# A change to a kernel

A Trainium2 kernel in raw Bass. Each change is traced through the code before it is run; then its result is given, and at the end why.

## The inputs

From the reference program:

~~~python
kernel_name = 'mk_metaformer_d1_conv_nchw256_r4_eb007f'
~~~

The reference program's inputs, by name, type and shape:

~~~text
x: float32 [2, 64, 16, 16]
L0_conv_w_qk: float32 [128, 64]
L0_conv_g_qk: float32 [128]
L0_conv_b_qk: float32 [128]
L0_conv_m_qk: float32 [128]
L0_conv_v_qk: float32 [128]
L0_conv_w_v: float32 [64, 64]
L0_conv_g_v: float32 [64]
L0_conv_b_v: float32 [64]
L0_conv_m_v: float32 [64]
L0_conv_v_v: float32 [64]
L0_conv_w_p: float32 [64, 64]
L0_conv_g_p: float32 [64]
L0_conv_b_p: float32 [64]
L0_conv_m_p: float32 [64]
L0_conv_v_p: float32 [64]
L0_ffn_Wr: float32 [64, 8]
L0_ffn_br: float32 [8]
L0_ffn_ln_g: float32 [8, 64]
L0_ffn_ln_b: float32 [8, 64]
L0_ffn_W1: float32 [8, 64, 256]
L0_ffn_b1: float32 [8, 256]
L0_ffn_W2: float32 [8, 256, 64]
L0_ffn_b2: float32 [8, 64]
~~~

## The kernel

This version passes the check below. Parts that the changes do not touch are left out, as marked.

~~~python
from contextlib import ExitStack
import numpy as np
import concourse.bass as bass
from concourse import mybir
F32 = mybir.dt.float32
F32R = mybir.dt.float32r
BF16 = mybir.dt.bfloat16
U32 = mybir.dt.uint32
ALU = mybir.AluOpType
ACT = mybir.ActivationFunctionType
AX = mybir.AxisListType
P = 128
B, C, N = 2, 64, 256
HEADS, HD = 8, 8
AREAS = 4
T = N // AREAS
HALVES = 2
NH = N // HALVES
AH = AREAS // HALVES
HP = HEADS // 2
E, HID = 8, 256
CH = E * HID // P
CE = HID // P
EP = E // 2
# ... lines 25 to 28 left out
MEAN_D = IDENT + P
HMASK = MEAN_D + 1
IOTA = HMASK + HEADS
QSCALE = IOTA + E
FOLD = QSCALE + 8
BMASK = FOLD + C
NCONST = BMASK + B
# ... lines 36 to 47 stand in the diff
def bias_col(p, k, i):
    return (p * CE + k) * 2 + i
def metaformer(nc, x_split, x_double, consts, params, wqkv, wproj, w1, w2, out):
    ctx = ExitStack()
    with ctx:
        def sb(name, shape, dt=F32):
            return ctx.enter_context(nc.sbuf_tensor(name, shape, dt))
        def sem(name):
            return ctx.enter_context(nc.semaphore(name))
        xs = sb("xs", [P, N + P + B])
        xd = sb("xd", [P, B, N])
# ... lines 59 to 65 stand in the diff
        w2s = sb("w2s", [P, CH, C])
        warm = sb("warm", [P, P], BF16)
        neghalf = sb("neghalf", [P, 4])
        xc = sb("xc", [P, N])
        sq = sb("sq", [P, N])
        vare = sb("vare", [P, HALVES, B])
        rstd = sb("rstd", [P, HALVES, B])
        xn = sb("xn", [P, N])
        ks = sb("ks", [P, N])
        qs = sb("qs", [P, N])
        kr = sb("kr", [P, N])
# ... lines 77 to 83 stand in the diff
        bnst0 = sb("bnst0", [P, 8])
        bnms = sb("bnms", [P, 4])
        bnst = sb("bnst", [P, 8])
        ptot = sb("ptot", [P, 1])
        cpt = sb("cpt", [P, 1])
        rowmax = sb("rowmax", [P, 2, HEADS])
        sdif = sb("sdif", [P, 2, HEADS, T])
        prob = sb("prob", [P, 2, HEADS * T])
        rsum = sb("rsum", [P, AREAS, HEADS])
        rz = sb("rz", [P, AREAS, HEADS])
# ... lines 94 to 97 left out
        xc2 = sb("xc2", [P, HALVES, B, NH])
        sq2 = sb("sq2", [P, HALVES, B, NH])
        var2 = sb("var2", [P, HALVES, 2, B])
        rstd2 = sb("rstd2", [P, HALVES, 2, B])
        xn2 = sb("xn2", [P, HALVES, B * NH])
        lgs = sb("lgs", [P, HALVES, B, E])
        lg = sb("lg", [P, HALVES, B, E])
        top = sb("top", [P, HALVES, B, 8])
        topi = sb("topi", [P, HALVES, B, 8], U32)
        dif = sb("dif", [P, HALVES, B])
# ... lines 108 to 120 stand in the diff
        XC = [bank[7], bank[6]]
        VARB = [bank[5], bank[4]]
        RB = [bank[3], bank[2]]
        QP = [bank[0], bank[4]]
# ... lines 125 to 163 stand in the diff
            sp.dma_start(xs[:, :], x_split).then_inc(l_xs, 16)
            sp.dma_start(par[:, :], params).then_inc(l_par, 16)
            sp.dma_start(wq[:, :, :], wqkv).then_inc(l_wq, 16)
            sp.dma_start(cst[:, :], consts).then_inc(l_cst, 16)
            sp.dma_start(wp[:, :], wproj).then_inc(l_wp, 16)
            sp.dma_start(w1s[:, :], w1).then_inc(l_w1, 16)
# ... lines 170 to 175 stand in the diff
        @block.gpsimd
        def _(pool):
# ... lines 178 to 184 stand in the diff
                pool.wait_ge(v_bn, 1)
                pool.tensor_tensor(bnr[:, :], bnv[:, :], neghalf[:, :], ALU.pow)\
                    .then_inc(g_bnr, 1)
            def norm1(f):
# ... lines 189 to 209 stand in the diff
                                   neghalf[:, 0:B], ALU.pow).then_inc(g_rstd2, 1)
            def k_masked(a):
                pool.wait_ge(l_cst, 16)
                pool.wait_ge(a_kaff, 1)
                pool.tensor_tensor(
# ... lines 215 to 247 stand in the diff
                act.wait_ge(g_warm, 1)
                act.activation(tiny[:, :], warm[:, 0:1], ACT.Exp)
            def squares1(f):
                act.wait_ge(p_xc, f + 1)
# ... lines 252 to 254 left out
            def k_out(f):
                act.wait_ge(p_k, f + 1)
                act.wait_ge(v_bn, 5)
                act.activation(ks[:, f * NH:(f + 1) * NH], KP[f][:, 0:NH], ACT.Copy, scale=bnst[:, 1:2])\
                    .then_inc(a_ks, 1)
            def q_out(f):
                act.wait_ge(p_q, f + 1)
                act.wait_ge(v_bn, 5)
                act.activation(qs[:, f * NH:(f + 1) * NH], QP[f][:, 0:NH], ACT.Copy, scale=bnst[:, 0:1])\
                    .then_inc(a_qs, 1)
            def k_shifted():
# ... lines 266 to 283 stand in the diff
                        a = AH * f + i
                        act.activation(vblk[rows, HP * a:HP * (a + 1), cols],
                                       VP[f][i * T:(i + 1) * T, 0:P].rearrange("p (a c) -> p a c", c=32)[:, :, cols],
                                       ACT.Copy).then_inc(a_v, 1)
            def exp(a):
                act.wait_ge(v_sub, a + 1)
                if a >= 2:
                    act.wait_ge(p_t, a - 1)
# ... lines 292 to 294 left out
            def turned(a):
                act.wait_ge(p_t, a + 1)
                if a >= 2:
                    act.wait_ge(p_o, a - 1)
                act.activation(probT[:, a % 2].rearrange("p h i -> p (h i)"), PT[a % 2][:, :],
                               ACT.Copy).then_inc(a_pt, 1)
            def inverse_sums(f):
                act.wait_ge(p_rz, f + 1)
                act.wait_ge(p_o, AH * (f + 1))
                act.activation(rzs[:, f, :], OT[f][:, AH * P:2 * AH * P], ACT.Copy,
                               scale=bnst[:, 2:3]).then_inc(a_rzs, 1)
# ... lines 306 to 312 stand in the diff
                    act.activation(wps[:, b].rearrange("p k o -> p (k o)"), MISC[:, 0:2 * P], ACT.Copy,
                                   scale=cst[:, BMASK + b:BMASK + b + 1]).then_inc(a_wps, 1)
            def squares2(f):
                act.wait_ge(p_xc2, f + 1)
                act.wait_ge(v_ptot, 2)
                act.activation(sq2[:, f].rearrange("p b n -> p (b n)"), XC2[f][:, 0:B * NH],
                               ACT.Square, bias=cpt[:, 0:1]).then_inc(a_sq2, 1)
            def tanh(f):
                act.wait_ge(v_top, 5 * f + 5)
# ... lines 322 to 337 stand in the diff
                               bias=cpt[:, 0:1]).then_inc(xc2_ready, 1)
            def gelu_table():
                act.activation(tiny[:, :], warm[:, 0:1], ACT.Gelu)
            exp_table()
            squares1(0)
# ... lines 343 to 349 stand in the diff
            v_blocks(0)
# ... lines 351 to 357 stand in the diff
            turned(1)
            inverse_sums(0)
            exp(2)
            squares2(0)
            centred2(0)
            turned(2)
            exp(3)
            turned(3)
            gelu_table()
            inverse_sums(1)
            tanh(0)
            gelu(0, 0)
            centred2(1)
            squares2(1)
            gelu(0, 1)
            gelu(0, 2)
            tanh(1)
            gelu(0, 3)
            gelu(1, 0)
            gelu(1, 1)
            gelu(1, 2)
            gelu(1, 3)
        @block.vector
        def _(dve):
            def bn_variance():
                dve.wait_ge(l_par, 16)
                dve.tensor_scalar(bnv[:, :], par[:, VAR:VAR + 4], EPS_BN, None, ALU.add).then_inc(v_bn, 1)
            def bn_scale():
                dve.wait_ge(g_bnr, 1)
# ... lines 387 to 401 left out
            def centred1(f):
                dve.wait_ge(p_xc, f + 1)
                if f == 0:
                    dve.wait_ge(a_sq, 1)
                dve.tensor_copy(xc[:, f * NH:(f + 1) * NH], XC[f][:, 0:NH]).then_inc(v_xc, 1)
            def variance1(f):
                dve.wait_ge(p_var, f + 1)
                dve.tensor_scalar(vare[:, f, :], VARB[f][:, 0:B], EPS_C, None, ALU.add)\
                    .then_inc(v_vare, 1)
            def normed1(f):
                dve.wait_ge(p_rb, f + 1)
                dve.wait_ge(v_xc, 2)
                dve.tensor_tensor(xn[:, f * NH:(f + 1) * NH], xc[:, f * NH:(f + 1) * NH],
                                  RB[f][:, 0:NH], ALU.mult).then_inc(v_xn, 1)
            def k_scaled(f):
                dve.wait_ge(a_ks, f + 1)
                dve.wait_ge(p_rb, f + 1)
                dve.tensor_tensor(kr[:, f * NH:(f + 1) * NH], ks[:, f * NH:(f + 1) * NH], RB[f][:, 0:NH],
                                  ALU.mult).then_inc(v_kr, 1)
            def q_scaled(f):
                dve.wait_ge(a_qs, f + 1)
                dve.wait_ge(p_rb, f + 1)
                dve.tensor_tensor(qr[:, f * NH:(f + 1) * NH], qs[:, f * NH:(f + 1) * NH], RB[f][:, 0:NH],
                                  ALU.mult).then_inc(v_qr, 1)
            def k_masked(a):
                dve.wait_ge(v_kr, a // AH + 1)
                dve.scalar_tensor_tensor(
                    out=kmask[:, a], in0=kr[:, None, a * T:(a + 1) * T].broadcast_to((P, HEADS, T)),
                    scalar=bnst[:, 5:6], in1=cst[:, HMASK:HMASK + HEADS, None].broadcast_to((P, HEADS, T)),
                    op0=ALU.add, op1=ALU.mult).then_inc(v_kmask, 1)
# ... lines 432 to 442 left out
            def prob_sum(a):
                dve.wait_ge(a_p, a + 1)
                dve.tensor_reduce(rsum[:, a, :], prob[:, a % 2, :].rearrange("p (h j) -> p h j", h=HEADS),
                                  AX.X, ALU.add).then_inc(v_sum, 1)
            def prob_inverse(f):
                areas = slice(AH * f, AH * (f + 1))
                dve.wait_ge(v_sum, AH * (f + 1))
                dve.reciprocal(rz[:, areas, :], rsum[:, areas, :]).then_inc(v_rz, 1)
            def prob_spread(f):
                areas = slice(AH * f, AH * (f + 1))
                dve.wait_ge(v_rz, f + 1)
                dve.tensor_copy(rzw[:, areas].rearrange("p a h r -> p (a h) r"),
                                rz[:, areas, :].rearrange("p a h -> p (a h)")[:, :, None]
                                .broadcast_to((P, AH * HEADS, P // HEADS))).then_inc(rzw_ready, 1)
            def normalise(f):
                dve.wait_ge(p_o, AH * (f + 1))
                dve.wait_ge(a_rzs, f + 1)
                dve.tensor_tensor(on[:, f].rearrange("p a b i -> p (a b i)"), OT[f][:, 0:AH * P],
                                  rzs[:, f, :], ALU.mult).then_inc(v_on, 1)
            def variance2(f):
                dve.wait_ge(p_var2, f + 1)
                dve.tensor_scalar(var2[:, f, 0, :], ROUT[f][:, AT[f]:AT[f] + B], 1.0 + EPS_T, EPS_T * EPS_T,
                                  ALU.mult, ALU.add).then_inc(v_var2, 1)
                dve.tensor_scalar(var2[:, f, 1, :], ROUT[f][:, AT[f]:AT[f] + B], EPS_T, None, ALU.add)\
                    .then_inc(v_var2, 1)
            def normed2(f):
                dve.wait_ge(p_rb2, f + 1)
                dve.wait_ge(xc2_ready, f + 1)
                dve.tensor_tensor(xn2[:, f, :], xc2[:, f].rearrange("p b n -> p (b n)"),
                                  XC2[f][:, 0:B * NH], ALU.mult).then_inc(v_xn2, 1)
            def router1(f):
                dve.wait_ge(p_lg, f + 1)
                dve.wait_ge(g_rstd2, 2 * f + 2)
                dve.tensor_tensor(lgs[:, f], ROUT[f][:, AT[f] + 64:AT[f] + 64 + B * E]
                                  .rearrange("p (b e) -> p b e", b=B),
                                  rstd2[:, f, 1, :, None].broadcast_to((P, B, E)), ALU.mult)\
                    .then_inc(v_lg, 1)
            def router2(f):
                dve.wait_ge(v_lg, 2 * f + 1)
                dve.tensor_tensor(lg[:, f], lgs[:, f], par[:, None, BR:BR + E].broadcast_to((P, B, E)),
                                  ALU.add).then_inc(v_lg, 1)
            def router3(f):
                dve.wait_ge(v_lg, 2 * f + 2)
                for b in range(B):
                    dve.max(top[:, f, b, :], lg[:, f, b, :]).then_inc(v_top, 1)
            def router4(f):
                dve.wait_ge(v_top, 5 * f + 2)
                for b in range(B):
                    dve.max_index(topi[:, f, b, :], top[:, f, b, :], lg[:, f, b, :]).then_inc(v_top, 1)
                dve.tensor_tensor(dif[:, f, :], top[:, f, :, 0], top[:, f, :, 1], ALU.subtract)\
                    .then_inc(v_top, 1)
            def router5(f):
                dve.wait_ge(v_top, 5 * f + 5)
                for i in range(2):
# ... lines 497 to 541 stand in the diff
                    .then_inc(v_ptot, 1)
                dve.tensor_copy(cpt[:, :], MISC[:, 386:387]).then_inc(v_ptot, 1)
            bn_variance()
            centred1(1)
# ... lines 546 to 568 left out
            prob_spread(0)
            score_max(2)
            score_sub(2)
            normalise(0)
# ... lines 573 to 582 stand in the diff
            router2(0)
# ... lines 584 to 629 stand in the diff
                pe.wait_ge(g_warm, 1)
                for _ in range(WARM):
                    fill(bank[0])
            def fill_later():
# ... lines 634 to 636 left out
                fill(bank[3])
            def centre1(f):
                pe.wait_ge(l_xs, 16)
                pe.matmul(XC[f][:, 0:NH], xs[:, CENTER:CENTER + P], xs[:, f * NH:(f + 1) * NH],
                          start=True, stop=True).then_inc(p_xc, 1)
            def var1_rows(f):
                pe.wait_ge(a_sq, f + 1)
                pe.matmul(VARB[f][:, 0:B], sq[:, f * NH:(f + 1) * NH], xs[:, MEAN_B:MEAN_B + B],
                          start=True, stop=True).then_inc(p_var, 1)
            def spread1(f):
                pe.wait_ge(l_cst, 16)
                pe.wait_ge(g_rstd, f + 1)
                for b in range(B):
                    mm = pe.matmul(RB[f][b * C:(b + 1) * C, 0:NH], rstd[:, f, b:b + 1].broadcast_to((P, C)),
                                   ident, start=True, stop=True)
                mm.then_inc(p_rb, 1)
            def project_k(f):
# ... lines 654 to 657 left out
                pe.matmul(KP[f][:, 0:NH], wq[:, 1, :], xc[:, f * NH:(f + 1) * NH], start=True, stop=True)\
                    .then_inc(p_k, 1)
            def project_q(f):
# ... lines 661 to 664 left out
                pe.matmul(QP[f][:, 0:NH], wq[:, 0, :], xc[:, f * NH:(f + 1) * NH], start=True, stop=True)\
                    .then_inc(p_q, 1)
            def project_v(f):
                pe.wait_ge(l_wq, 16)
                pe.wait_ge(v_xn, f + 1)
                pe.wait_ge(v_xc, 2)
                pe.wait_ge(a_sq, 2)
# ... lines 672 to 687 stand in the diff
                    pe.wait_ge(v_xn, a + 1)
                    pe.wait_ge(v_kr, a + 1)
                    pe.wait_ge(v_qr, a + 1)
                else:
                    pe.wait_ge(a_pt, a - 1)
                for h in range(HP):
                    mm = pe.transpose(PT[a % 2][:, h * P:(h + 1) * P], prob[:, a % 2, h * P:(h + 1) * P], ident)
                mm.then_inc(p_t, 1)
            def attend(a):
                f, i = a // AH, a % AH
                pe.wait_ge(a_pt, a + 1)
# ... lines 699 to 706 stand in the diff
                mm.then_inc(p_o, 1)
            def inverse_rows(f):
                pe.wait_ge(rzw_ready, f + 1)
# ... lines 710 to 716 stand in the diff
                mm.then_inc(p_rz, 1)
            def scale_wp():
                pe.wait_ge(wpr_ready, 1)
                pe.wait_ge(l_cst, 16)
                pe.wait_ge(a_v, 2 * AH)
                pe.matmul(MISC[:, 0:P], wpr[:, :], xs[0:C, None, CENTER:CENTER + C].broadcast_to((C, 2, C)),
                          start=True, stop=True)
                pe.matmul(MISC[:, P:2 * P], wpr[:, :], cst[0:C, None, FOLD:FOLD + C].broadcast_to((C, 2, C)),
                          start=True, stop=True).then_inc(p_wps, 1)
            def shift_of_v():
# ... lines 727 to 730 left out
                pe.matmul(MISC[:, 386:387], xs[:, CENTER:CENTER + P], bnst[:, 7:8], start=False, stop=True)\
                    .then_inc(p_pt, 1)
            def centre_residual(f):
# ... lines 734 to 736 left out
                else:
                    pe.wait_ge(a_v, 2 * AH * HALVES)
                pe.matmul(XC2[f][:, 0:B * NH], xs[:, CENTER:CENTER + P],
                          xd[:, :, f * NH:(f + 1) * NH], start=True, stop=False)
            def centre_projected(f):
                pe.wait_ge(a_wps, 2)
                pe.wait_ge(v_on, f + 1)
                for b in range(B):
                    mm = pe.matmul(XC2[f][:, b * NH:(b + 1) * NH], wps[:, b, 0, :], on[:, f, :, b, :],
                                   start=False, stop=(b == B - 1))
                mm.then_inc(p_xc2, 1)
            def var2_rows(f):
# ... lines 749 to 751 left out
                for b in range(B):
                    mm = pe.matmul(ROUT[f][:, AT[f] + b:AT[f] + b + 1], sq2[:, f, b, :], cst[:, MEAN_D:MEAN_D + 1],
                                   start=True, stop=True)
                mm.then_inc(p_var2, 1)
            def spread2(f):
                pe.wait_ge(g_rstd2, 2 * f + 1)
                pe.wait_ge(xc2_ready, f + 1)
                if f == 1:
                    pe.wait_ge(v_lg, 3)
                for b in range(B):
                    mm = pe.transpose(XC2[f][:, b * NH:(b + 1) * NH],
                                      rstd2[:, f, 0, b:b + 1].broadcast_to((P, P)), ident)
                mm.then_inc(p_rb2, 1)
            def logits(f):
                pe.wait_ge(xc2_ready, f + 1)
                pe.wait_ge(v_var2, 2 * f + 2)
                for b in range(B):
# ... lines 769 to 794 stand in the diff
                if n == 1:
                    pe.wait_ge(a_pt, AREAS)
                for k in range(CE):
# ... lines 798 to 844 stand in the diff
            fill(bank[2])
            var1_rows(0)
            var1_rows(1)
# ... lines 848 to 852 left out
            fill(bank[2])
            fill(bank[2])
            fill(bank[2])
            spread1(1)
            scores(0)
            scores(1)
            project_v(0)
# ... lines 860 to 878 stand in the diff
            turn(2)
            var2_rows(0)
            logits(0)
            spread2(0)
            turn(3)
            hidden(0, 0)
            attend(2)
            attend(3)
            inverse_rows(1)
# ... lines 888 to 919 stand in the diff
    first = np.zeros((P, P + B), np.float32)
    first[:, 0:P] = np.eye(P) - same / C
    first[:, P:P + B] = (row[:, None] // C == np.arange(B)) / C
    c = np.zeros((P, NCONST), np.float32)
# ... lines 924 to 930 stand in the diff
    c[:, BMASK:BMASK + B] = (row[:, None] // HD) % B == np.arange(B)
    return first, c
def kernel(**inputs):
    import concourse.bacc as bacc
    from concourse.bass_utils import run_bass_kernel_spmd
    a = {k.replace("L0_", ""): np.asarray(v) for k, v in inputs.items()}
    x = a["x"].reshape(B, C, N)
    split = lambda v: np.tile(v, 2)
    head = lambda v: np.repeat(v.reshape(HEADS, 1, HD), B, 1).reshape(P)
    par = np.zeros((P, NPAR), np.float32)
    for col, kind in ((GAMMA, "g"), (BETA, "b"), (MEAN, "m"), (VAR, "v")):
        qk = a[f"conv_{kind}_qk"]
        par[:, col] = split(qk[:C])
        par[:, col + 1] = split(qk[C:])
        par[:, col + 2] = head(a[f"conv_{kind}_v"])
# ... lines 946 to 954 stand in the diff
    wqkv = np.zeros((B, C, 3, P), np.float32)
    wv = np.zeros((B, C, HEADS, B, HD), np.float32)
    for b in range(B):
        wqkv[b, :, 0, b * C:(b + 1) * C] = a["conv_w_qk"][:C].T
# ... lines 959 to 964 stand in the diff
        "x_double": np.tile(x.transpose(1, 0, 2), (2, 1, 1)),
# ... lines 966 to 972 stand in the diff
    arrays = {k: np.ascontiguousarray(v) for k, v in arrays.items()}
    nc = bacc.Bacc("TRN2", target_bir_lowering=False, num_devices=1)
    aps = [nc.dram_tensor(k, v.shape, F32, kind="ExternalInput").ap() for k, v in arrays.items()]
    out = nc.dram_tensor("out", (P, N), F32, kind="ExternalOutput").ap()
    metaformer(nc, *aps, out)
    r = run_bass_kernel_spmd(nc, [arrays], core_ids=[0])
    got = np.asarray(r.results[0]["out"])
    return got.reshape(a["x"].shape)
~~~

## The check

Each version is built for the chip and then run in the instruction-level simulator with its race detector on. The run must end, and the outputs must be finite and agree with the reference within bounds. A version can fail by a data race, a semaphore race, a deadlock, NaN or inf, wrong values, a read of memory that it has not written, or a refusal by the build. The simulator fills memory that was never written with NaN and refuses most reads of bytes that still belong to an earlier tile.

## Change 1, to the kernel above

~~~diff
--- before.py
+++ after.py
@@ -36,12 +36,10 @@
 GAMMA, BETA, MEAN, VAR = 0, 4, 8, 12
 LNG = 16
 LNB = LNG + EP
-B2 = LNB + E
-B1 = B2 + EP
+B1 = LNB + EP
 BR = B1 + CH
 WR = BR + E
 NPAR = WR + E
-G_RING = 4
 WARM = 6
 def chunk(p, k, i):
     return (p + i * EP) * CE + k
@@ -59,7 +57,7 @@
         cst = sb("cst", [P, NCONST])
         par = sb("par", [P, NPAR])
         wq = sb("wq", [P, 3, P])
-        wp = sb("wp", [C, P])
+        wp = sb("wp", [C, P + C])
         wpr = sb("wpr", [C, P])
         wps = sb("wps", [P, B, 2, P])
         w1s = sb("w1s", [P, EP * HID])
@@ -77,7 +75,7 @@
         qr = sb("qr", [P, N])
         kaff = sb("kaff", [P, AH, T])
         kmask = sb("kmask", [P, AREAS, HEADS, T])
-        qblk = sb("qblk", [P, AREAS, B, T])
+        qaff = sb("qaff", [P, N])
         vblk = sb("vblk", [P, AREAS * HP, 32])
         bnv = sb("bnv", [P, 4])
         bnr = sb("bnr", [P, 4])
@@ -108,13 +106,12 @@
         th = sb("th", [P, HALVES, B])
         g12 = sb("g12", [P, HALVES, 2, B])
         eq = sb("eq", [P, HALVES, 2, B, E])
-        gate = sb("gate", [P, HALVES, B, E, C])
-        gateT = sb("gateT", [P, HALVES, EP, B * NH])
-        w1g = sb("w1g", [P, EP * HID])
-        cb = sb("cb", [P, CH])
-        hg = sb("hg", [P, G_RING, CE, 2, B * NH])
-        yg = sb("yg", [P, HALVES, EP, B * NH])
-        acc = sb("acc", [P, HALVES, 3, B * NH])
+        eqs = sb("eqs", [P, HALVES, 2, B, E])
+        gate = sb("gate", [P, HALVES, 2, B, E])
+        gsm = sb("gsm", [E, HALVES, B * NH])
+        gates = sb("gates", [P, HALVES, EP, 2, B * NH])
+        xe = sb("xe", [P, HALVES, EP, B * NH])
+        hg = sb("hg", [P, HALVES * EP, CE, 2, B * NH])
         res = sb("res", [P, HALVES, NH])
         tiny = sb("tiny", [P, 1])
         bank = [ctx.enter_context(nc.psum_tensor(f"bank{i}", [P, 512], F32)) for i in range(8)]
@@ -125,39 +122,37 @@
         KP = [bank[1], bank[5]]
         VP = [bank[7], bank[6]]
         S = [bank[0], bank[1]]
-        BIAS = bank[5][:, 0:CH]
         PT = [bank[3], bank[2]]
         OT = [bank[4], bank[5]]
         MISC = bank[7]
         XC2 = [bank[7], bank[6]]
         ROUT = [bank[4], bank[6]]
         AT = [0, 2 * P]
-        GATE = bank[7]
+        GATE = [bank[7], bank[7]]
         H = [[bank[0], bank[1]], [bank[2], bank[3]]]
-        Y = [bank[4], bank[5]]
-        FIN = [bank[6], bank[7]]
+        FIN = [bank[4], bank[5]]
         ident = cst[:, IDENT:IDENT + P]
         (l_xs, l_cst, l_par, l_wq, l_wp, l_xd, l_w1, l_w2) = (
             sem("l_" + n) for n in ("xs", "cst", "par", "wq", "wp", "xd", "w1", "w2"))
         stored = sem("stored")
-        (p_xc, p_var, p_rb, p_q, p_k, p_v, p_pt, p_s, p_t, p_o, p_rz, p_cb, p_wps, p_xc2, p_var2,
-         p_rb2, p_lg, p_gate, p_h, p_y, p_fin) = (sem("p_" + n) for n in (
-            "xc", "var", "rb", "q", "k", "v", "ptot", "s", "t", "o", "rz", "cb", "wps", "xc2",
-            "var2", "rb2", "lg", "gate", "h", "y", "fin"))
+        (p_xc, p_var, p_rb, p_q, p_k, p_v, p_pt, p_s, p_t, p_o, p_rz, p_wps, p_xc2, p_var2,
+         p_rb2, p_lg, p_gate, p_h, p_fin) = (sem("p_" + n) for n in (
+            "xc", "var", "rb", "q", "k", "v", "ptot", "s", "t", "o", "rz", "wps", "xc2",
+            "var2", "rb2", "lg", "gate", "h", "fin"))
         (a_sq, a_ks, a_qs, a_kaff, a_q, a_v, a_wps, a_p, a_pt, a_rzs, a_sq2, a_th, a_g) = (sem("a_" + n) for n in (
             "sq", "ks", "qs", "kaff", "q", "v", "wps", "prob", "probT", "rzs", "sq2", "tanh", "gelu"))
         (v_xc, v_vare, v_xn, v_bn, v_kr, v_qr, v_kmask, v_ptot, v_max, v_sub, v_sum, v_rz, v_on, v_var2,
-         v_xn2, v_lg, v_top, v_g12, v_eq, v_cb, v_yg, v_res) = (
+         v_xn2, v_lg, v_top, v_eq, v_eqs, v_gate, v_gsm, v_res) = (
             sem("v_" + n) for n in (
                 "xc", "vare", "xn", "bn", "kr", "qr", "kmask", "ptot", "max", "sub", "sum", "rz", "on",
-                "var2", "xn2", "lg", "top", "g12", "eq", "cb", "yg", "res"))
+                "var2", "xn2", "lg", "top", "eq", "eqs", "gate", "gsm", "res"))
         (xc2_ready, wpr_ready, rzw_ready) = (sem(n) for n in ("xc2_ready", "wpr_ready", "rzw_ready"))
-        gate_spread = [sem(f"gate_spread{i}") for i in range(2)]
-        pairs_added = [sem(f"pairs_added{f}") for f in range(HALVES)]
-        gate_turned = [sem(f"gate_turned{i}") for i in range(2)]
-        (g_warm, g_neg, g_zero, g_rstd, g_bnr, g_kmask, g_w1g, g_rstd2) = (
+        xe_ready = [sem(f"xe_ready{n}") for n in range(HALVES * EP)]
+        gate_landed = [sem(f"gate_landed{n}") for n in range(HALVES * EP)]
+        gated = [[sem(f"gated{n}_{k}") for k in range(CE)] for n in range(HALVES * EP)]
+        (g_warm, g_neg, g_zero, g_rstd, g_bnr, g_kmask, g_rstd2) = (
             sem("g_" + n) for n in (
-                "warm", "neg", "zero", "rstd", "bnr", "kmask", "w1g", "rstd2"))
+                "warm", "neg", "zero", "rstd", "bnr", "kmask", "rstd2"))
         block = ctx.enter_context(nc.Block())
         @block.sync
         def _(sp):
@@ -170,6 +165,13 @@
             sp.dma_start(xd[:, :, :], x_double).then_inc(l_xd, 16)
             sp.dma_start(w2s[:, :, :], w2).then_inc(l_w2, 16)
             for f in range(HALVES):
+                sp.wait_ge(v_gsm, f + 1)
+                for p in range(EP):
+                    for i in range(2):
+                        e = p + i * EP
+                        sp.dma_start(gates[:, f, p, i, :], gsm[e:e + 1, f, :].broadcast_to((P, B * NH)))\
+                            .then_inc(gate_landed[f * EP + p], 16)
+            for f in range(HALVES):
                 sp.wait_ge(v_res, f + 1)
                 sp.dma_start(out[:, f * NH:(f + 1) * NH], res[:, f, :]).then_inc(stored, 16)
             sp.wait_ge(stored, 16 * HALVES)
@@ -178,7 +180,6 @@
             def zeros():
                 pool.memset(warm[:, :], 0.0).then_inc(g_warm, 1)
                 pool.memset(neghalf[:, :], -0.5).then_inc(g_neg, 1)
-                pool.memset(qblk[:, :, :, :], 0.0).then_inc(g_zero, 1)
                 pool.memset(vblk[:, :, :], 0.0).then_inc(g_zero, 1)
             def bn_inverse():
                 pool.wait_ge(g_neg, 1)
@@ -189,21 +190,6 @@
                 pool.wait_ge(v_vare, f + 1)
                 pool.tensor_tensor(rstd[:, f], vare[:, f], neghalf[:, 0:B], ALU.pow)\
                     .then_inc(g_rstd, 1)
-            def w1_scaled(p):
-                if p == 0:
-                    pool.wait_ge(l_par, 16)
-                    pool.wait_ge(l_w1, 16)
-                cols = slice(p * HID, (p + 1) * HID)
-                pool.tensor_scalar(w1g[:, cols], w1s[:, cols], par[:, LNG + p:LNG + p + 1], 1.0,
-                                   ALU.mult, ALU.mult).then_inc(g_w1g, 1)
-            def gates_spread(f, i):
-                pool.wait_ge(v_eq, 4 * f + 4)
-                experts = slice(i * E // 2, (i + 1) * E // 2)
-                shape = (P, B, E // 2, C)
-                pool.tensor_tensor(gate[:, f, :, experts, :],
-                                   eq[:, f, 0, :, experts, None].broadcast_to(shape),
-                                   eq[:, f, 1, :, experts, None].broadcast_to(shape), ALU.add)\
-                    .then_inc(gate_spread[i], 1)
             def norm2(f, i):
                 pool.wait_ge(v_var2, 2 * f + i + 1)
                 pool.tensor_tensor(rstd2[:, f, i], var2[:, f, i],
@@ -215,33 +201,33 @@
                     kmask[:, a], kaff[:, None, a - AH, :].broadcast_to((P, HEADS, T)),
                     cst[:, HMASK:HMASK + HEADS, None].broadcast_to((P, HEADS, T)), ALU.mult)\
                     .then_inc(g_kmask, 1)
-            def added(f, i):
-                pool.wait_ge(v_yg, f * EP + i + 2)
-                if i > 0:
-                    pool.wait_ge(pairs_added[f], i)
-                pool.tensor_tensor(acc[:, f, i, :], acc[:, f, i - 1, :] if i else yg[:, f, 0, :], yg[:, f, i + 1, :],
-                                  ALU.add).then_inc(pairs_added[f], 1)
+            def expert_input(f, p):
+                pool.wait_ge(v_xn2, f + 1)
+                pool.tensor_scalar(xe[:, f, p, :], xn2[:, f, :], par[:, LNG + p:LNG + p + 1],
+                                   par[:, LNB + p:LNB + p + 1], ALU.mult, ALU.add)\
+                    .then_inc(xe_ready[f * EP + p], 1)
+            def hidden_gated(f, p, k):
+                n = f * EP + p
+                pool.wait_ge(gate_landed[n], 32)
+                pool.wait_ge(a_g, 2 * CE * n + 2 * (k + 1))
+                pool.tensor_tensor(hg[:, n, k], hg[:, n, k], gates[:, f, p], ALU.mult).then_inc(gated[n][k], 1)
             zeros()
             bn_inverse()
             norm1(0)
             norm1(1)
-            w1_scaled(0)
-            w1_scaled(1)
             k_masked(2)
             k_masked(3)
-            w1_scaled(2)
-            w1_scaled(3)
             norm2(0, 0)
             norm2(0, 1)
-            gates_spread(0, 0)
-            gates_spread(0, 1)
             norm2(1, 0)
             norm2(1, 1)
-            gates_spread(1, 0)
-            gates_spread(1, 1)
-            added(0, 0)
-            added(0, 1)
-            added(0, 2)
+            hidden_gated(0, 0, 1)
+            hidden_gated(0, 1, 1)
+            hidden_gated(0, 2, 1)
+            hidden_gated(0, 3, 1)
+            hidden_gated(1, 0, 1)
+            hidden_gated(1, 1, 1)
+            hidden_gated(1, 2, 1)
         @block.scalar
         def _(act):
             def exp_table():
@@ -266,18 +252,13 @@
                 act.wait_ge(v_kr, 2)
                 act.activation(kaff[:, :, :].rearrange("p a j -> p (a j)"), kr[:, NH:2 * NH], ACT.Identity,
                                bias=bnst[:, 5:6]).then_inc(a_kaff, 1)
-            def q_blocks(f):
+            def q_shifted(f):
                 act.wait_ge(v_qr, f + 1)
-                act.wait_ge(g_zero, 2)
-                for b in range(B):
-                    rows = slice(b * C, (b + 1) * C)
-                    act.activation(qblk[rows, AH * f:AH * (f + 1), b, :],
-                                   qr[rows, f * NH:(f + 1) * NH].rearrange("p (a i) -> p a i", a=AH),
-                                   ACT.Identity, bias=bnst[rows, 4:5])\
-                        .then_inc(a_q, 1)
+                act.activation(qaff[:, f * NH:(f + 1) * NH], qr[:, f * NH:(f + 1) * NH],
+                               ACT.Identity, bias=bnst[:, 4:5]).then_inc(a_q, 1)
             def v_blocks(f):
                 act.wait_ge(p_v, f + 1)
-                act.wait_ge(g_zero, 2)
+                act.wait_ge(g_zero, 1)
                 for i in range(AH):
                     for h in range(2):
                         rows, cols = slice(h * T, (h + 1) * T), slice(16 * h, 16 * h + 16)
@@ -306,7 +287,7 @@
             def projection_scale():
                 act.wait_ge(l_wp, 16)
                 act.wait_ge(v_bn, 5)
-                act.activation(wpr[:, :], wp[:, :], ACT.Copy, scale=bnst[0:C, 3:4]).then_inc(wpr_ready, 1)
+                act.activation(wpr[:, :], wp[:, 0:P], ACT.Copy, scale=bnst[0:C, 3:4]).then_inc(wpr_ready, 1)
             def scaled_wp():
                 act.wait_ge(p_wps, 1)
                 for b in range(B):
@@ -322,16 +303,12 @@
                 act.activation(th[:, f, :], dif[:, f, :], ACT.Tanh, scale=0.5).then_inc(a_th, 1)
             def gelu(f, p):
                 n = f * EP + p
-                if n == 0:
-                    act.wait_ge(v_cb, 1)
-                if n >= G_RING:
-                    act.wait_ge(p_y, n - G_RING + 1)
                 act.wait_ge(p_h, n + 1)
                 for k in range(CE):
                     for i in range(2):
                         c = bias_col(p, k, i)
-                        act.activation(hg[:, n % G_RING, k, i, :], H[n % 2][i][:, k * B * NH:(k + 1) * B * NH],
-                                       ACT.Gelu, bias=cb[:, c:c + 1]).then_inc(a_g, 1)
+                        act.activation(hg[:, n, k, i, :], H[n % 2][i][:, k * B * NH:(k + 1) * B * NH],
+                                       ACT.Gelu, bias=par[:, B1 + c:B1 + c + 1]).then_inc(a_g, 1)
             def centred2(f):
                 act.wait_ge(p_xc2, f + 1)
                 act.activation(xc2[:, f].rearrange("p b n -> p (b n)"), XC2[f][:, 0:B * NH], ACT.Identity,
@@ -343,7 +320,7 @@
             squares1(1)
             k_out(0)
             q_out(0)
-            q_blocks(0)
+            q_shifted(0)
             k_out(1)
             q_out(1)
             projection_scale()
@@ -351,7 +328,7 @@
             scaled_wp()
             exp(0)
             k_shifted()
-            q_blocks(1)
+            q_shifted(1)
             v_blocks(1)
             exp(1)
             turned(0)
@@ -497,45 +474,35 @@
                     dve.tensor_tensor(eq[:, f, i], cst[:, None, IOTA:IOTA + E].broadcast_to((P, B, E)),
                                       topi[:, f, :, i:i + 1].broadcast_to((P, B, E)), ALU.is_equal)\
                         .then_inc(v_eq, 1)
-            def gates1(f):
+            def gate_parts(f):
+                dve.wait_ge(v_eq, 2 * f + 2)
+                dve.tensor_tensor(eqs[:, f, 0], eq[:, f, 0], eq[:, f, 1], ALU.add).then_inc(v_eqs, 1)
+                dve.tensor_tensor(eqs[:, f, 1], eq[:, f, 0], eq[:, f, 1], ALU.subtract).then_inc(v_eqs, 1)
+            def gates_made(f):
                 dve.wait_ge(a_th, f + 1)
-                dve.tensor_scalar(g12[:, f, 0, :], th[:, f, :], 0.5, 0.5, ALU.mult, ALU.add)\
-                    .then_inc(v_g12, 1)
-                dve.tensor_scalar(g12[:, f, 1, :], th[:, f, :], -0.5, 0.5, ALU.mult, ALU.add)\
-                    .then_inc(v_g12, 1)
-            def gates2(f):
-                dve.wait_ge(v_g12, 2 * f + 2)
-                for i in range(2):
-                    dve.wait_ge(v_eq, 4 * f + 2)
-                    dve.tensor_tensor(eq[:, f, i], eq[:, f, i],
-                                      g12[:, f, i, :, None].broadcast_to((P, B, E)), ALU.mult)\
-                        .then_inc(v_eq, 1)
-            def gates_turned(f, i):
-                dve.wait_ge(p_gate, 2 * f + i + 1)
-                dve.tensor_copy(gateT[:, f, 2 * i:2 * i + 2, :].rearrange("p e n -> p (e n)"),
-                                GATE[:, :]).then_inc(gate_turned[i], 1)
-            def mix(f, p):
+                dve.wait_ge(v_eqs, 2 * f + 2)
+                for b in range(B):
+                    dve.scalar_tensor_tensor(out=gate[:, f, 0, b, :], in0=eqs[:, f, 1, b, :], scalar=th[:, f, b:b + 1],
+                                             in1=eqs[:, f, 0, b, :], op0=ALU.mult, op1=ALU.add)\
+                        .then_inc(v_gate, 1)
+            def gates_turned(f):
+                dve.wait_ge(p_gate, f + 1)
+                dve.tensor_scalar(gsm[:, f, :], GATE[f][0:E, 0:B * NH], 0.5, None, ALU.mult).then_inc(v_gsm, 1)
+            def expert_input(f, p):
+                dve.wait_ge(v_xn2, f + 1)
+                dve.tensor_scalar(xe[:, f, p, :], xn2[:, f, :], par[:, LNG + p:LNG + p + 1],
+                                  par[:, LNB + p:LNB + p + 1], ALU.mult, ALU.add)\
+                    .then_inc(xe_ready[f * EP + p], 1)
+            def hidden_gated(f, p, k):
                 n = f * EP + p
-                dve.wait_ge(p_y, n + 1)
-                dve.wait_ge(gate_turned[p // 2], f + 1)
-                dve.scalar_tensor_tensor(out=yg[:, f, p, :], in0=Y[n % 2][:, 0:B * NH],
-                                         scalar=par[:, B2 + p:B2 + p + 1],
-                                         in1=gateT[:, f, p, :], op0=ALU.add, op1=ALU.mult)\
-                    .then_inc(v_yg, 1)
-            def added(f, i):
-                dve.wait_ge(v_yg, f * EP + i + 2)
-                if i > 0:
-                    dve.wait_ge(pairs_added[f], i)
-                dve.tensor_tensor(acc[:, f, i, :], acc[:, f, i - 1, :] if i else yg[:, f, 0, :], yg[:, f, i + 1, :],
-                                  ALU.add).then_inc(pairs_added[f], 1)
+                dve.wait_ge(gate_landed[n], 32)
+                dve.wait_ge(a_g, 2 * CE * n + 2 * (k + 1))
+                dve.tensor_tensor(hg[:, n, k], hg[:, n, k], gates[:, f, p], ALU.mult).then_inc(gated[n][k], 1)
             def result(f):
-                dve.wait_ge(p_fin, 1 + 2 * f)
+                dve.wait_ge(p_fin, f + 1)
                 dve.scalar_tensor_tensor(out=res[:, f, :], in0=FIN[f][:, 0:NH], scalar=ptot[:, 0:1],
                                          in1=xs[:, f * NH:(f + 1) * NH], op0=ALU.add, op1=ALU.add)\
                     .then_inc(v_res, 1)
-            def bias_sum():
-                dve.wait_ge(p_cb, 1)
-                dve.tensor_tensor(cb[:, :], BIAS, par[:, B1:B1 + CH], ALU.add).then_inc(v_cb, 1)
             def projected_shift():
                 dve.wait_ge(p_pt, 1)
                 dve.tensor_scalar(ptot[:, :], MISC[:, 384:385], bnst[:, 7:8], None, ALU.add)\
@@ -573,10 +540,13 @@
             score_max(3)
             score_sub(3)
             variance2(0)
-            bias_sum()
             prob_sum(2)
             router1(0)
             normed2(0)
+            expert_input(0, 0)
+            expert_input(0, 1)
+            expert_input(0, 2)
+            expert_input(0, 3)
             prob_sum(3)
             prob_inverse(1)
             prob_spread(1)
@@ -584,46 +554,37 @@
             router3(0)
             router4(0)
             router5(0)
-            gates1(0)
-            gates2(0)
+            gate_parts(0)
+            gates_made(0)
+            gates_turned(0)
             normalise(1)
             variance2(1)
             router1(1)
             normed2(1)
+            expert_input(1, 0)
+            expert_input(1, 1)
+            expert_input(1, 2)
+            expert_input(1, 3)
             router2(1)
             router3(1)
             router4(1)
             router5(1)
-            gates_turned(0, 0)
-            mix(0, 0)
-            gates1(1)
-            gates2(1)
-            gates_turned(0, 1)
-            mix(0, 1)
-            mix(0, 2)
-            gates_turned(1, 0)
-            mix(0, 3)
-            gates_turned(1, 1)
-            mix(1, 0)
-            mix(1, 1)
-            added(1, 0)
-            mix(1, 2)
-            added(1, 1)
-            mix(1, 3)
+            gate_parts(1)
+            hidden_gated(0, 0, 0)
+            gates_made(1)
+            gates_turned(1)
+            hidden_gated(0, 1, 0)
+            hidden_gated(0, 2, 0)
+            hidden_gated(0, 3, 0)
+            hidden_gated(1, 0, 0)
+            hidden_gated(1, 1, 0)
+            hidden_gated(1, 2, 0)
+            hidden_gated(1, 3, 0)
+            hidden_gated(1, 3, 1)
             result(0)
             result(1)
         @block.tensor
         def _(pe):
-            def expert_bias(c):
-                if c == 0:
-                    pe.wait_ge(l_w1, 16)
-                    pe.wait_ge(l_par, 16)
-                    pe.wait_ge(a_ks, 2)
-                p = c // CE
-                mm = pe.matmul(BIAS[:, 2 * c:2 * c + 2], w1s[:, c * P:(c + 1) * P],
-                               par[:, LNB + 2 * p:LNB + 2 * p + 2], start=True, stop=True)
-                if c == EP * CE - 1:
-                    mm.then_inc(p_cb, 1)
             def fill(scratch):
                 pe.matmul(scratch[:, :], warm[:, :], warm[:, 0:1].broadcast_to((P, 512)), start=True, stop=True)
             def warm_up():
@@ -672,16 +633,17 @@
                 pe.matmul(VP[f][:, 0:P], xn[:, f * NH:(f + 1) * NH], wq[:, 2, :], start=True, stop=True)\
                     .then_inc(p_v, 1)
             def scores(a):
+                pe.wait_ge(a_q, a // AH + 1)
                 if a < 2:
-                    pe.wait_ge(a_q, B)
                     pe.wait_ge(v_kmask, a + 1)
                 else:
-                    pe.wait_ge(a_q, 2 * B)
                     pe.wait_ge(v_sub, a - 1)
                     pe.wait_ge(g_kmask, a - 1)
-                pe.matmul(S[a % 2][:, :], qblk[:, a].rearrange("p b i -> p (b i)"),
-                          kmask[:, a].rearrange("p h j -> p (h j)"), start=True, stop=True)\
-                    .then_inc(p_s, 1)
+                for b in range(B):
+                    rows = slice(b * C, (b + 1) * C)
+                    mm = pe.matmul(S[a % 2][rows, :], qaff[rows, a * T:(a + 1) * T],
+                                   kmask[rows, a].rearrange("p h j -> p (h j)"), start=True, stop=True)
+                mm.then_inc(p_s, 1)
             def turn(a):
                 pe.wait_ge(a_p, a + 1)
                 if a < 2:
@@ -699,8 +661,6 @@
                 pe.wait_ge(a_v, 2 * AH * (f + 1))
                 if a == 0:
                     pe.wait_ge(a_qs, 2)
-                if a == AH:
-                    pe.wait_ge(v_cb, 1)
                 for h in range(HP):
                     mm = pe.matmul(OT[f][32 * h:32 * h + 32, i * P:(i + 1) * P], vblk[:, a * HP + h, :],
                                    probT[:, a % 2, h, :], start=True, stop=True)
@@ -710,7 +670,7 @@
                 if f == 0:
                     pe.wait_ge(a_qs, 2)
                 else:
-                    pe.wait_ge(v_cb, 1)
+                    pe.wait_ge(a_ks, 2)
                 for i in range(AH):
                     mm = pe.transpose(OT[f][:, (AH + i) * P:(AH + i + 1) * P],
                                       rzw[:, AH * f + i].rearrange("p h r -> p (h r)"), ident)
@@ -769,26 +729,20 @@
                     mm = pe.matmul(ROUT[f][:, AT[f] + 64 + b * E:AT[f] + 64 + (b + 1) * E], xc2[:, f, b, :],
                                    par[:, WR:WR + E], start=True, stop=True)
                 mm.then_inc(p_lg, 1)
-            def gate_rows(f, i):
-                pe.wait_ge(gate_spread[i], f + 1)
-                if f == 0 and i == 0:
+            def gate_rows(f):
+                pe.wait_ge(v_gate, 2 * f + 2)
+                if f == 0:
                     pe.wait_ge(v_xn2, 1)
-                elif i == 0:
-                    pe.wait_ge(gate_turned[1], f)
                 else:
-                    pe.wait_ge(gate_turned[0], f + 1)
-                for p in range(2 * i, 2 * i + 2):
-                    for b in range(B):
-                        mm = pe.transpose(GATE[:, ((p % 2) * B + b) * NH:((p % 2) * B + b + 1) * NH],
-                                          gate[:, f, b, 2 * p:2 * p + 2, :].rearrange("p e c -> p (e c)"), ident)
+                    pe.wait_ge(v_gsm, 1)
+                for b in range(B):
+                    mm = pe.transpose(GATE[f][0:E, b * NH:(b + 1) * NH], gate[:, f, 0, b, :], ident)
                 mm.then_inc(p_gate, 1)
             def hidden(f, p):
                 n = f * EP + p
-                if f == 0:
-                    pe.wait_ge(g_w1g, p + 1)
-                if p == 0:
-                    pe.wait_ge(v_xn2, f + 1)
+                pe.wait_ge(xe_ready[n], 1)
                 if n == 0:
+                    pe.wait_ge(l_w1, 16)
                     pe.wait_ge(v_sub, AREAS)
                 if n >= 2:
                     pe.wait_ge(a_g, 2 * CE * (n - 1))
@@ -798,47 +752,34 @@
                     for i in range(2):
                         rows = slice(i * C, (i + 1) * C)
                         c = (p * CE + k) * P
-                        mm = pe.matmul(H[n % 2][i][:, k * B * NH:(k + 1) * B * NH], w1g[rows, c:c + P],
-                                       xn2[rows, f, :], start=True, stop=True)
+                        mm = pe.matmul(H[n % 2][i][:, k * B * NH:(k + 1) * B * NH], w1s[rows, c:c + P],
+                                       xe[rows, f, p, :], start=True, stop=True)
                 mm.then_inc(p_h, 1)
             def expert_out(f, p):
                 n = f * EP + p
                 if n == 0:
                     pe.wait_ge(l_w2, 16)
+                for k in range(CE):
+                    pe.wait_ge(gated[n][k], 1)
+                    for i in range(2):
+                        for b in range(B):
+                            mm = pe.matmul(FIN[f][b * C:(b + 1) * C, 0:NH], w2s[:, chunk(p, k, i), :],
+                                           hg[:, n, k, i, b * NH:(b + 1) * NH], start=False,
+                                           stop=(p == EP - 1 and k == CE - 1 and i == 1))
+                if p == EP - 1:
+                    mm.then_inc(p_fin, 1)
+            def projected_rows(f):
+                pe.wait_ge(v_on, f + 1)
+                if f == 0:
                     pe.wait_ge(v_lg, 1)
-                elif n == 1:
-                    pe.wait_ge(v_on, 2)
-                else:
-                    pe.wait_ge(v_yg, n - 1)
-                for k in range(CE):
-                    pe.wait_ge(a_g, 2 * CE * n + 2 * (k + 1))
-                    for i in range(2):
-                        mm = pe.matmul(Y[n % 2][i * C:(i + 1) * C, 0:B * NH], w2s[:, chunk(p, k, i), :],
-                                       hg[:, n % G_RING, k, i, :], start=(k == 0), stop=(k == CE - 1))
-                mm.then_inc(p_y, 1)
-            def projected_rows(f):
-                if f == 0:
-                    pe.wait_ge(v_xn2, 2)
-                    pe.wait_ge(v_lg, 3)
-                else:
-                    pe.wait_ge(gate_turned[1], 2)
                 for b in range(B):
                     pe.matmul(FIN[f][b * C:(b + 1) * C, 0:NH], wps[:, b, 1, 0:C], on[:, f, :, b, :],
                               start=True, stop=False)
-            def sum_rows(f, i):
-                if f == 0:
-                    pe.wait_ge(pairs_added[f], EP - 1)
-                    pairs = acc[:, f, EP - 2, :]
-                elif i == 0:
-                    pe.wait_ge(pairs_added[f], EP - 2)
-                    pairs = acc[:, f, EP - 3, :]
-                else:
-                    pe.wait_ge(v_yg, EP * (f + 1))
-                    pairs = yg[:, f, EP - 1, :]
-                for b in range(B):
-                    mm = pe.matmul(FIN[f][b * C:(b + 1) * C, 0:NH], cst[:, FOLD:FOLD + C],
-                                   pairs[:, b * NH:(b + 1) * NH], start=False, stop=(i == 1))
-                mm.then_inc(p_fin, 1)
+            def shift_rows(f):
+                pe.wait_ge(v_gsm, f + 1)
+                for b in range(B):
+                    pe.matmul(FIN[f][b * C:(b + 1) * C, 0:NH], wp[0:E, P:P + C], gsm[:, f, b * NH:(b + 1) * NH],
+                              start=False, stop=False)
             warm_up()
             centre1(0)
             centre1(1)
@@ -860,19 +801,13 @@
             project_v(1)
             scale_wp()
             fill_later()
-            for c in range(0, 3):
-                expert_bias(c)
             shift_of_v()
             turn(0)
             scores(2)
-            for c in range(3, 5):
-                expert_bias(c)
             scores(3)
             centre_residual(0)
             turn(1)
             attend(0)
-            for c in range(5, EP * CE):
-                expert_bias(c)
             attend(1)
             inverse_rows(0)
             centre_projected(0)
@@ -888,32 +823,29 @@
             centre_residual(1)
             hidden(0, 1)
             centre_projected(1)
+            projected_rows(0)
             expert_out(0, 0)
             var2_rows(1)
             hidden(0, 2)
             logits(1)
             spread2(1)
             expert_out(0, 1)
-            gate_rows(0, 0)
-            gate_rows(0, 1)
+            gate_rows(0)
             hidden(0, 3)
             expert_out(0, 2)
             hidden(1, 0)
+            shift_rows(0)
             expert_out(0, 3)
-            gate_rows(1, 0)
-            gate_rows(1, 1)
+            gate_rows(1)
             hidden(1, 1)
+            projected_rows(1)
             expert_out(1, 0)
             hidden(1, 2)
             expert_out(1, 1)
-            projected_rows(0)
-            sum_rows(0, 1)
-            projected_rows(1)
             hidden(1, 3)
             expert_out(1, 2)
+            shift_rows(1)
             expert_out(1, 3)
-            sum_rows(1, 0)
-            sum_rows(1, 1)
 def shape_constants():
     row = np.arange(P)
     same = row[:, None] // C == row[None, :] // C
@@ -924,7 +856,7 @@
     c[:, IDENT:IDENT + P] = np.eye(P)
     c[:, MEAN_D] = 1.0 / P
     c[:, HMASK:HMASK + HEADS] = (row[:, None] % C) // HD == np.arange(HEADS)
-    c[:, IOTA:IOTA + E] = np.arange(E).reshape(2, EP).T.reshape(E)
+    c[:, IOTA:IOTA + E] = np.arange(E)
     c[:, QSCALE:QSCALE + 8] = 1.0
     c[:, [QSCALE, QSCALE + 4]] = HD ** -0.5
     c[:, FOLD:FOLD + C] = row[:, None] % C == np.arange(C)
@@ -946,9 +878,7 @@
         par[:, col + 3] = split(a[f"conv_{kind}_p"])
     pairs = lambda v: v.reshape(2, EP, *v.shape[1:])
     par[:, LNG:LNG + EP] = pairs(a["ffn_ln_g"]).transpose(0, 2, 1).reshape(P, EP)
-    for i in range(2):
-        par[i * C:(i + 1) * C, LNB + i:LNB + E:2] = pairs(a["ffn_ln_b"])[i].T
-    par[:, B2:B2 + EP] = pairs(a["ffn_b2"]).transpose(0, 2, 1).reshape(P, EP)
+    par[:, LNB:LNB + EP] = pairs(a["ffn_ln_b"]).transpose(0, 2, 1).reshape(P, EP)
     par[:, B1:B1 + CH] = pairs(a["ffn_b1"]).reshape(2, EP, CE, P).transpose(3, 1, 2, 0).reshape(P, CH)
     par[:, BR:BR + E] = a["ffn_br"]
     par[:C, WR:WR + E] = a["ffn_Wr"]
@@ -959,6 +889,9 @@
         wqkv[b, :, 1, b * C:(b + 1) * C] = a["conv_w_qk"][C:].T
         wv[b, :, :, b, :] = a["conv_w_v"].T.reshape(C, HEADS, HD)
     wqkv[:, :, 2, :] = wv.reshape(B, C, P)
+    wproj = np.zeros((C, P + C), np.float32)
+    wproj[:, :P] = np.repeat(a["conv_w_p"].reshape(C, HEADS, 1, HD), B, 2).reshape(C, P)
+    wproj[:E, P:] = a["ffn_b2"]
     first, rest = shape_constants()
     arrays = {
         "x_split": np.concatenate([x.reshape(P, N), first], 1),
@@ -966,7 +899,7 @@
         "consts": rest,
         "params": par,
         "wqkv": wqkv.reshape(P, 3, P),
-        "wproj": np.repeat(a["conv_w_p"].reshape(C, HEADS, 1, HD), B, 2).reshape(C, P),
+        "wproj": wproj,
         "w1": pairs(a["ffn_W1"]).transpose(0, 2, 1, 3).reshape(P, EP * HID),
         "w2": a["ffn_W2"].reshape(CH, P, C).transpose(1, 0, 2),
     }
~~~

### Trace

1. The diff in order.
- Columns: B2 and G_RING go; LNB is now EP wide; `wp` is `[C, P + C]`.
- `qblk` becomes `qaff [P, N]`. New tiles are `eqs`, a small `gate`, `gsm`, `gates` and `xe`; `hg` has 8 slots. `gateT`, `w1g`, `cb`, `yg` and `acc` go.
- Banks: `BIAS` and `Y` go, `GATE` is bank 7 twice, and `FIN` is banks 4 and 5.
- Semaphores: p_cb, p_y, v_cb, v_yg, v_g12, g_w1g, `gate_spread`, `pairs_added` and `gate_turned` go; v_eqs, v_gate, v_gsm, `xe_ready[8]`, `gate_landed[8]` and `gated[8][2]` arrive.
- SP: 16 broadcast DMAs `gsm` to `gates`.
- Pool: one memset less, W1 scaling, gate spreading and adds go, and `hidden_gated(.., 1)` arrives.
- ACT: `q_shifted`; `gelu` takes its bias from `par`.
- DVE: `gate_parts`, `gates_made`, `gates_turned`, `expert_input`, `hidden_gated`.
- PE: `scores` is split per b; `gate_rows`, `hidden`, `expert_out`, `projected_rows` and `shift_rows` are rewritten and the call list altered.
- Host: IOTA order, LNB packing, `wproj` with b2.

2. Space. New bytes per partition: hg 8*2*2*256*4 = 32768, gates 16384, xe 8192, qaff 1024, gsm 2048. Removed: old hg 16384, gateT 8192, gate 8192, yg 8192, acc 6144, w1g 4096, qblk 2048. Growth is about 7 KiB. The printed semaphores stay near 105, below the 256 on the core, of which some are reserved.

3. `scores`. For b = 0 rows 0..63 go in and out, for b = 1 rows 64..127. Does that mix row tiles in one bank × quadrant? The outputs are `S[a % 2][rows, :]`, quadrants 0-1 and 2-3, so each row half meets its own quadrants, and each `start=True` clears only its own. One `a_q` increment per f matches `a // AH + 1`. Is bank 0 free of QP[0] at `scores(0)`? a_q 1 follows v_qr 1, which follows a_qs 1, the read of QP[0]. Bank 1 (KP[0]) is covered by v_kmask, then v_kr, then a_ks.

4. Removed v_cb waits. `attend(2)` writes bank 5, where KP[1] stood. `scores(2)`, earlier on PE, waits `g_kmask`, which follows a_kaff, then `v_kr` 2, then `a_ks` 2. KP[1] has been read.

5. `g_zero` now reaches 1 by the vblk memset alone, and `v_blocks` waits 1. The count fits.

6. `expert_input` writes `xe[:, f, p, :]` after `v_xn2`; `hidden` waits `xe_ready[n]` 1. For n = 0 it also waits l_w1 and v_sub 4. The params were already waited on by DVE, and ACT's `bnst` chain follows from them too.

7. FIN[0] in bank 4. `projected_rows(0)` waits v_on 1, which covers OT[0] (normalise waits a_rzs 1), and v_lg 1, router1's read of ROUT[0]. That router1 waits g_rstd2 2, so variance2(0) is done as well. FIN[1] waits v_on 2. No later `start=True` falls in bank 4 after `projected_rows(0)`, so the open accumulation keeps its bits.

8. Gate arithmetic. eqs0 + th*eqs1 gives (1+th) for the first expert and (1-th) for the second; the factor 0.5 in `gates_turned` makes the gates. IOTA is now plain, and rows e = p + 4i match the DMA's `e = p + i * EP`. v_gate reaches 2 per f, as `gate_rows` asks.

9. Now the order of gating against PE's queue. PE's calls after `centre_projected(1)` are: `projected_rows(0)`, `expert_out(0, 0)`, `var2_rows(1)`, `hidden(0, 2)`, `logits(1)`, `spread2(1)`, `expert_out(0, 1)`, `gate_rows(0)`.
What does `expert_out(0, 0)` need? n = 0, k = 0: `pe.wait_ge(gated[n][k], 1)`, that is gated[0][0] >= 1.
Its only incrementer is `hidden_gated(0, 0, 0)` on DVE. gated[0][1] comes from Pool's `hidden_gated(0, 0, 1)`.

10. `hidden_gated(0, 0, 0)` begins with `wait_ge(gate_landed[n], 32)`. gate_landed[0] is raised only by SP's two DMAs for f = 0, p = 0, after `sp.wait_ge(v_gsm, f + 1)`, v_gsm >= 1. v_gsm is raised only in `gates_turned`, behind `dve.wait_ge(p_gate, f + 1)`, p_gate >= 1. p_gate is raised only by the last transpose of `gate_rows`.

11. `gate_rows(0)` stands on PE behind `expert_out(0, 0)`. Could PE reach it anyway? The Trainium skill's TensorE page lets the queue pull only LDWEIGHTS ahead; matmuls stay in program order, and a wait on PE's own stream holds what follows. So PE stops at gated[0][0] = 0, and p_gate stays 0.

12. Might another route raise p_gate or gated[0][0]? The old `expert_out` waited on a_g only, with gates applied to its output later, so that order worked. The new code gates before the product, yet the two `expert_out` calls kept their place. No other printed line increments either semaphore, and the call list here is fully printed in the diff's hunk.

13. State at the stop: PE at gated[0][0]; DVE at `gates_turned(0)` on p_gate 1, in front of `normalise(1)` too; SP on v_gsm 1; Pool in `norm2(1, 0)` on v_var2 3, since DVE never reaches variance2(1); ACT held for want of later PE or DVE work. No data decides this.

14. Remaining places. `gate_rows(1)` waits v_gsm 1 against bank 7's earlier reader, which fits. `shift_rows` uses K = 8 operands at partition 0 on both sides, legal. `result` waits p_fin f + 1, one per f. The in-place multiply of `hg` waits 2*CE*n + 2(k+1) gelus, which matches.

15. Weighing. Up to `expert_out(0, 0)` every new access found has an ordering line, and no operand looked illegal. The circle PE, DVE, SP, DVE, PE holds on every schedule. The forecast is a deadlock at PE's wait on gated[0][0].

Verdict before the run: it deadlocks (chance of passing: 2 in 100).

### Result

The version was refused by the build.

~~~text
ValueError: Cannot broadcast partition dimension for SBTensorHandle or PSumTensorHandle
  line 910, in kernel: metaformer(nc, *aps, out)
  line 157, in metaformer: @block.sync
  line 172, in _: sp.dma_start(gates[:, f, p, i, :], gsm[e:e + 1, f, :].broadcast_to((P, B * NH)))\
~~~

## Trying a fix

The message refuses a partition broadcast of an SBUF operand. Line 172 takes the single row `gsm[e:e + 1, f, :]` and asks `broadcast_to((P, B * NH))`, so dim 0 grows from 1 to 128 partitions. Lines 910 and 157 are only the call path. The change added this line. One repair is a source whose rows may repeat: storing `gsm[:, f, :]` to DRAM and waiting for 16 before the 16 reads keeps the landing tiles and counts. No other printed DMA has this slip.

Step 9's circle stands behind it. `gate_rows(0)` must precede `centre_projected(1)`; `expert_out(0, 0)` must follow `spread2(1)`, since DVE needs `variance2(1)` to `normed2(1)` first; `gate_rows(1)` must precede `expert_out(0, 1)`, whose DVE gating follows `gates_turned(1)`.

~~~diff
--- before.py
+++ after.py
@@ -46,5 +46,5 @@
 def bias_col(p, k, i):
     return (p * CE + k) * 2 + i
-def metaformer(nc, x_split, x_double, consts, params, wqkv, wproj, w1, w2, out):
+def metaformer(nc, x_split, x_double, consts, params, wqkv, wproj, w1, w2, out, gate_dram):
     ctx = ExitStack()
     with ctx:
@@ -136,4 +136,5 @@
             sem("l_" + n) for n in ("xs", "cst", "par", "wq", "wp", "xd", "w1", "w2"))
         stored = sem("stored")
+        gate_stored = sem("gate_stored")
         (p_xc, p_var, p_rb, p_q, p_k, p_v, p_pt, p_s, p_t, p_o, p_rz, p_wps, p_xc2, p_var2,
          p_rb2, p_lg, p_gate, p_h, p_fin) = (sem("p_" + n) for n in (
@@ -167,8 +168,11 @@
             for f in range(HALVES):
                 sp.wait_ge(v_gsm, f + 1)
+                sp.dma_start(gate_dram[f * E:(f + 1) * E, :], gsm[:, f, :]).then_inc(gate_stored, 16)
+                sp.wait_ge(gate_stored, 16 * (f + 1))
                 for p in range(EP):
                     for i in range(2):
                         e = p + i * EP
-                        sp.dma_start(gates[:, f, p, i, :], gsm[e:e + 1, f, :].broadcast_to((P, B * NH)))\
+                        sp.dma_start(gates[:, f, p, i, :],
+                                     gate_dram[f * E + e:f * E + e + 1, :].broadcast_to((P, B * NH)))\
                             .then_inc(gate_landed[f * EP + p], 16)
             for f in range(HALVES):
@@ -823,19 +827,19 @@
             centre_residual(1)
             hidden(0, 1)
+            gate_rows(0)
             centre_projected(1)
             projected_rows(0)
-            expert_out(0, 0)
             var2_rows(1)
             hidden(0, 2)
             logits(1)
             spread2(1)
+            expert_out(0, 0)
+            hidden(0, 3)
+            gate_rows(1)
             expert_out(0, 1)
-            gate_rows(0)
-            hidden(0, 3)
             expert_out(0, 2)
             hidden(1, 0)
             shift_rows(0)
             expert_out(0, 3)
-            gate_rows(1)
             hidden(1, 1)
             projected_rows(1)
@@ -908,5 +912,6 @@
     aps = [nc.dram_tensor(k, v.shape, F32, kind="ExternalInput").ap() for k, v in arrays.items()]
     out = nc.dram_tensor("out", (P, N), F32, kind="ExternalOutput").ap()
-    metaformer(nc, *aps, out)
+    gate_dram = nc.dram_tensor("gate_dram", (HALVES * E, B * NH), F32, kind="ExternalOutput").ap()
+    metaformer(nc, *aps, out, gate_dram)
     r = run_bass_kernel_spmd(nc, [arrays], core_ids=[0])
     got = np.asarray(r.results[0]["out"])
~~~

The broadcast now repeats a DRAM row, which the message's rule does not name, and the store is waited on in full before any read. In the new PE order every wait met has a producer that needs only earlier PE calls, for both halves. New risks are one more semaphore and a second output tensor, used as scratch. The later engine blocks were never built, so a fault in them could still show. The pass is more likely than not. Chance of passing: 72 in 100.

The patched version passed the check.

The run confirms that the two mends together pass the check; neither was tested alone, and nothing ran on a chip. The patch cures the fault. It gives up the direct `gsm` to `gates` copy for a DRAM round trip, and `expert_out(0, 0)` ahead of `var2_rows(1)`. The wait is "16 * (f + 1)" before eight reads per half. Each "must" holds only for the printed DVE order: `gates_turned(0)` could move behind `normalise(1)`. The claim that every wait met has a producer rests in part on left-out lines, such as 749 to 751 in `var2_rows`.

## Why change 1 failed

The deciding rule comes from the build's message; the Trainium skill's SBUF page gives the related rule for compute engines, that an operand's partitions come from dim 0 alone. The skill's DMA page allows a source to repeat, so repeating a source is no fault as such; the build refused the repeat over the partitions of an on-chip handle. Before the change the gates were broadcast by Pool with dim 0 kept at `P`, then transposed on PE, and no DMA widened an on-chip row.

On a chip. The build refuses this version, so no program exists and nothing reaches a chip.

The trace in hindsight. Step 1 noted "16 broadcast DMAs `gsm` to `gates`", and step 8 used only their row index. No step formed the shapes, yet step 15 said "no operand looked illegal". The printed compute broadcasts of SBUF tiles keep dim 0 unchanged.

The deadlock was not run. The printed order still held a circle, but steps 11, 13 and 15 put PE at the wrong place. `centre_projected(1)` comes before `expert_out(0, 0)` and waits `v_on` 2. `normalise(1)` stood behind `gates_turned(0)`, which needs `p_gate` 1. PE would stop there first, with `gate_rows(0)` still behind it. Step 12 was also wrong that the old `expert_out` waited on `a_g` only: its old code also waits on `l_w2` and `v_lg` at n = 0, on `v_on` at n = 1 and, from n = 2 on, on `v_yg`, which follows the gates.

The trace also stopped at one circle. Besides it and the one at `centre_projected(1)`, the order held others, through `var2_rows(1)` and through `gate_rows(1)`; the patched version's PE order has none of these.

To carry over. When a change adds a `broadcast_to` on an SBUF or PSUM operand, write out the shape before and after it: dim 0 must keep its size; here the repeat over partitions came from a DRAM copy of the row. Do this before following semaphores, since a build refusal comes before any deadlock.
